# A change to a kernel

A Trainium2 kernel in Tile. Each change is traced through the code before it is run; then its result is given, and at the end why.

## The inputs

From the reference program:

~~~python
kernel_name = 'mk_decoder_preln_d1_seqx_r4_49a13c'
~~~

The reference program's inputs, by name, type and shape:

~~~text
x: float32 [16, 256, 256]
ctx_1024: float32 [16, 256, 256]
mask_1x1xSxS2_ik0: int32 [1, 1, 256, 256]
L0_attn_Wq: float32 [256, 256]
L0_attn_Wk: float32 [256, 256]
L0_attn_Wv: float32 [256, 256]
L0_attn_Wb: float32 [256, 4]
L0_attn_wq_conv: float32 [256, 4]
L0_attn_wk_conv: float32 [256, 4]
L0_attn_wv_conv: float32 [256, 4]
L0_attn_fir_long: float32 [4, 64, 64]
L0_attn_fir_short: float32 [4, 64, 5]
L0_attn_Wg1: float32 [272, 256]
L0_attn_bg1: float32 [256]
L0_attn_Wg2: float32 [256, 4]
L0_attn_bg2: float32 [4]
L0_attn_logit_temp: float32 [1]
L0_attn_conv_res_logit: float32 [4]
L0_attn_Wres: float32 [256, 4]
L0_attn_bres: float32 [4]
L0_attn_Wog1: float32 [264, 128]
L0_attn_bog1: float32 [128]
L0_attn_Wog2: float32 [128, 1]
L0_attn_bog2: float32 [1]
L0_attn_norm_w: float32 [64]
L0_attn_Wo: float32 [256, 256]
L0_xattn_Wq: float32 [256, 256]
L0_xattn_Wk: float32 [256, 256]
L0_xattn_Wv: float32 [256, 256]
L0_xattn_Wo: float32 [256, 256]
L0_ffn_clip_x: float32 [1]
L0_ffn_clip_down: float32 [1]
L0_ffn_w_gate: float32 [704, 256]
L0_ffn_w_up: float32 [704, 256]
L0_ffn_w_down: float32 [256, 704]
~~~

## The kernel

This version passes the check below. Parts that the changes do not touch are left out, as marked.

~~~python
from contextlib import ExitStack
import numpy as np
import concourse.bass as bass
import concourse.tile as tile
from concourse import bass_isa, mybir
from concourse._compat import with_exitstack
F32 = mybir.dt.float32
BF16 = mybir.dt.bfloat16
I32 = mybir.dt.int32
AF = mybir.ActivationFunctionType
ALU = mybir.AluOpType
AX = mybir.AxisListType
DRAM = bass.MemoryType.DRAM
P = 128
B, L, D = 16, 256, 256
NT = B * L // P
NG = 4
NGR = NT // NG
H, DH = 4, 64
NU = NG * H
XH, XD = 16, 16
KL, KS = 64, 5
IFF = 704
NI = 6
GSTAT = 16
CHG = 16
MAGIC = 12582912.0
RSQRT0 = float(0x5F3759DF)
QMAX = 127.0
EPS = 1e-5
MASKED = 3.0e38
UW = P * P + P
C_ID, C_UP, C_BLK, C_PAR, C_YM, C_EYE, N_CONST = 0, 128, 256, 258, 260, 292, 548
def const_matrices():
    p, f = np.arange(P)[:, None], np.arange(P)[None, :]
    half = np.stack([p[:, 0] // DH == e for e in range(2)], axis=1)
    par = np.stack([-0.25 * ((p[:, 0] % 32) // XD == e) for e in range(2)], axis=1)
    ymask = (p % 32 >= 16) & (f[:, :32] < 16)
    eye = np.broadcast_to(np.eye(16).reshape(1, 256), (P, 256))
    return np.concatenate([p == f, p <= f, half, par, ymask, eye], axis=1).astype(np.float32)
@with_exitstack
def decoder_kernel(ctx: ExitStack, tc: tile.TileContext, a: dict, out: bass.AP, dbg=None):
    nc = tc.nc
    dbg = dbg or {}
    def mm(o, lhsT, rhs, start=True, stop=True, **kw):
        nc.tensor.matmul(o, lhsT=lhsT, rhs=rhs, start=start, stop=stop, **kw)
    st_q = nc.gpsimd
    psum = ctx.enter_context(tc.tile_pool(name="psum", bufs=8, space=bass.MemoryType.PSUM))
    def bank(dtype=F32):
        return psum.tile([P, 512 if dtype == F32 else 1024], dtype, tag="bank", name="bank")
    def rows(name, n):
        return bass.AP(a[name].tensor, 0, [[0, P], [1, n]])
    def new(pool, shape, tag, dtype=F32, bufs=None):
        return pool.tile(shape, dtype, tag=tag, name=tag, bufs=bufs)
    cpool = ctx.enter_context(tc.tile_pool(name="const", bufs=1))
    dpool = ctx.enter_context(tc.tile_pool(name="dram", bufs=1, space=DRAM))
    cm = new(cpool, [P, N_CONST], "cm")
    nc.sync.dma_start(cm, a["consts"])
    ident = cm[:, C_ID : C_ID + P]
    upper = cm[:, C_UP : C_UP + P]
    blk2 = cm[:, C_BLK : C_BLK + 2]
    hpar = cm[:, C_PAR : C_PAR + 2]
    ymask = cm[:, C_YM : C_YM + 32]
    eye16 = cm[:, C_EYE : C_EYE + 256]
    ident16 = new(cpool, [P, P], "ident16", BF16)
    nc.vector.tensor_copy(ident16, ident)
    def wide(ap, n):
        return ap.unsqueeze(2).to_broadcast([ap.shape[0], ap.shape[1], n])
    def every(ap, n):
        return ap.unsqueeze(1).to_broadcast([ap.shape[0], n, ap.shape[1]])
    def heads_of(ap):
        return ap.rearrange("p n (h d) -> p (n h) d", d=DH)
    def rsqrt(pool, x, tag):
        n = x.shape[1]
        w = new(pool, [P, n], tag + "w")
        y = new(pool, [P, n], tag + "y")
        nc.vector.tensor_scalar(w.bitcast(I32), x.bitcast(I32), 1, None, ALU.arith_shift_right)
        nc.vector.tensor_scalar(y.bitcast(I32), w.bitcast(I32), -1.0, RSQRT0, ALU.mult, ALU.add)
        for _ in range(3):
            nc.vector.tensor_tensor(w, y, y, ALU.mult)
            nc.vector.scalar_tensor_tensor(w, w, -0.5, x, ALU.mult, ALU.mult)
            nc.vector.scalar_tensor_tensor(y, w, 1.5, y, ALU.add, ALU.mult)
        return y
    def layernorm(pool, dst, src, tag):
        n = src.shape[1]
        mv = new(pool, [P, n, 2], tag + "mv")
        for i in range(n):
            st = new(pool, [P, 6], tag + "st", bufs=4)
            nc.vector.bn_stats(st, src[:, i, :])
            nc.vector.bn_aggr(mv[:, i, :], st)
        e = new(pool, [P, n], tag + "e")
        nc.vector.tensor_scalar(e, mv[:, :, 1], EPS, None, ALU.add)
        r = rsqrt(pool, e, tag)
        for i in range(n):
            nc.vector.tensor_scalar(
                dst[:, i, :], src[:, i, :], mv[:, i, 0:1], r[:, i : i + 1], ALU.subtract, ALU.mult
            )
    def to_channels(src, n):
        halves = []
        for c in range(2):
            ps = bank()
            for i in range(n):
                nc.tensor.transpose(ps[:, i * P : (i + 1) * P], src[:, i, c * P : (c + 1) * P], ident)
            halves.append(ps)
        return halves
    x_t = a["x"].rearrange("b (s p) d -> p (b s) d", p=P)
    out_t = out.rearrange("b (s p) d -> p (b s) d", p=P)
    v_d = dbg.get("v_d") or new(dpool, [NT, P, D], "v_d")
    long_d = dbg.get("long_d") or new(dpool, [NT, P, D], "long_d")
    short_d = dbg.get("short_d") or new(dpool, [NT, P, D], "short_d")
    hT_d = [new(dpool, [P, 2, NG * P], f"hT_d{g}") for g in range(NGR)]
    dlt_d = [dbg["dlt_d"][g] if dbg else new(dpool, [P, NG, D], f"dlt_d{g}") for g in range(NGR)]
    x2_d = [dbg["x2_d"][g] if dbg else new(dpool, [P, NG, D], f"x2_d{g}") for g in range(NGR)]
    xn_d = [new(dpool, [P, NG, D], f"xn_d{g}") for g in range(NGR)]
    rgate = new(cpool, [P, NT, H], "rgate")
    xmax = new(cpool, [P, NT], "xmax")
    s1 = ctx.enter_context(ExitStack())
    wp = s1.enter_context(tc.tile_pool(name="w1", bufs=1))
    a0 = s1.enter_context(tc.tile_pool(name="a0", bufs=2))
    a1 = s1.enter_context(tc.tile_pool(name="a1", bufs=1))
    sm = s1.enter_context(tc.tile_pool(name="sm", bufs=2))
    tp = s1.enter_context(tc.tile_pool(name="tp", bufs=2))
    proj = {}
    for name in ("v", "k", "q"):
        w = new(wp, [P, 2, D], "w" + name)
        nc.sync.dma_start(w, a[f"L0_attn_W{name}"].rearrange("(k p) o -> p k o", p=P))
        cw = new(wp, [P, 2, 4], "cw" + name)
        nc.sync.dma_start(cw, a[f"L0_attn_w{name}_conv"].rearrange("(k p) t -> p k t", p=P))
        proj[name] = w, cw
    wbr = new(wp, [P, 2, 2 * H], "wbr")
    nc.sync.dma_start(wbr[:, :, :H], a["L0_attn_Wb"].rearrange("(k p) o -> p k o", p=P))
    nc.sync.dma_start(wbr[:, :, H:], a["L0_attn_Wres"].rearrange("(k p) o -> p k o", p=P))
    bbr = new(wp, [P, 2 * H], "bbr")
    nc.vector.memset(bbr[:, :H], 0.0)
    nc.sync.dma_start(bbr[:, H:], rows("L0_attn_bres", H))
    def project(name, hT, dst):
        w, cw = proj[name]
        for m in range(2):
            ps = bank()
            for k in range(2):
                mm(ps, w[:, k, m * P : (m + 1) * P], hT[:, k, :], k == 0, k == 1)
            nc.scalar.activation(dst[:, m, :], ps, AF.Copy, scale=cw[:, m, 3:4])
            src = ps.rearrange("p (b t) -> p b t", b=2)
            acc = dst[:, m, :].rearrange("p (b t) -> p b t", b=2)
            for d in range(1, 4):
                nc.vector.scalar_tensor_tensor(
                    acc[:, :, d:], src[:, :, : L - d], cw[:, m, 3 - d : 4 - d], acc[:, :, d:], ALU.mult, ALU.add
                )
        nc.scalar.activation(dst, dst, AF.Silu)
    def stage_a0(g):
        tl = slice(NG * g, NG * (g + 1))
        xt = new(a0, [P, NG, D], "xt")
        nc.sync.dma_start(xt, x_t[:, tl, :])
        layernorm(sm, xt, xt, "ln1")
        hT = new(a0, [P, 2, NG * P], "hT0")
        for c, ps in enumerate(to_channels(xt, NG)):
            nc.scalar.copy(hT[:, c, :], ps)
        st_q.dma_start(hT_d[g], hT)
        vT = new(a0, [P, 2, NG * P], "vT", bufs=1)
        project("v", hT, vT)
        v = new(a0, [P, NG, D], "v0", bufs=1)
        for i in range(2):
            ps = bank().rearrange("p (s d) -> p s d", s=2)
            for s in range(2):
                t = 2 * i + s
                for c in range(2):
                    nc.tensor.transpose(ps[:, s, c * P : (c + 1) * P], vT[:, c, t * P : (t + 1) * P], ident)
            nc.scalar.copy(v[:, 2 * i : 2 * i + 2, :], ps)
        st_q.dma_start(v_d[tl].rearrange("n p d -> p n d"), v)
    QC = 4 * CHG
    vshift = []
    for j in range(2):
        t = new(tp, [P, NT, QC], f"vshift{j}", bufs=1)
        nc.gpsimd.memset(t[:DH, 0::2, :], 0.0)
        vshift.append(t)
    def stage_fir(q, pair):
        cs = slice(q * QC, (q + 1) * QC)
        if pair == 0:
            vn = new(tp, [P, NT, QC], "vn", bufs=1)
            nc.sync.dma_start(vn, v_d.rearrange("n p d -> p n d")[:, :, cs])
            vs = vshift[q % 2]
            nc.sync.dma_start(vs[:DH, 1::2, :], v_d[0::2, DH:, cs].rearrange("n p d -> p n d"))
            nc.sync.dma_start(vs[DH:, :, :], v_d[:, :DH, cs].rearrange("n p d -> p n d"))
            stage_fir.v = vn, vs
        vn, vs = stage_fir.v
        for name, dst in (("fir_long", long_d), ("fir_short", short_d)):
            o = new(tp, [P, NT, 2 * CHG], "firout", bufs=2)
            for e in range(2):
                tz = new(tp, [P, 64, CHG], "tz", bufs=3)
                nc.sync.dma_start(tz, a[name][q * 4 + pair * 2 + e])
                ps = bank().rearrange("p (c n) -> p c n", c=CHG)
                for i in range(CHG):
                    ch = (pair * 2 + e) * CHG + i
                    mm(ps[:DH, i, :], tz[:, :, i], vs[:, :, ch])
                    mm(ps[DH:, i, :], tz[:, :, i], vn[:, :, ch])
                nc.scalar.copy(o[:, :, e * CHG : (e + 1) * CHG], ps.rearrange("p c n -> p n c"))
            c0 = q * QC + pair * 2 * CHG
            st_q.dma_start(dst[:, :, c0 : c0 + 2 * CHG].rearrange("n p d -> p n d"), o)
    NBUF = 2
    u_d, u64s = [], []
    zero = new(wp, [P, NU * 32], "zero")
    nc.gpsimd.memset(zero, 0.0)
    for j in range(NBUF):
        t = new(dpool, [NU, P, 32], f"u_d{j}")
        nc.sync.dma_start(t.rearrange("u p f -> p u f"), zero.rearrange("p (u f) -> p u f", u=NU))
        u_d.append(t)
        t = new(a1, [P, NU, 64], f"u64_{j}")
        nc.gpsimd.memset(t, 0.0)
        u64s.append(t)
    def stage_a1(g):
        tl = slice(NG * g, NG * (g + 1))
        hT = new(a1, [P, 2, NG * P], "hT", bufs=1)
        nc.sync.dma_start(hT, hT_d[g])
        v = new(a1, [P, NG, D], "v", bufs=2)
        nc.sync.dma_start(v, v_d[tl].rearrange("n p d -> p n d"))
        ps = bank()[:, : NG * 2 * H].rearrange("p (s o) -> p s o", s=NG)
        for t in range(NG):
            for k in range(2):
                mm(ps[:, t, :], hT[:, k, t * P : (t + 1) * P], wbr[:, k, :], k == 0, k == 1)
        z = new(sm, [P, NG, 2 * H], "zbr")
        nc.vector.tensor_tensor(z, ps, every(bbr, NG), ALU.add)
        e1 = new(sm, [P, NG, 2 * H], "e1")
        nc.scalar.activation(e1, z, AF.Tanh, scale=0.5)
        nc.vector.tensor_scalar(e1, e1, 1.0, 0.5, ALU.add, ALU.mult)
        nc.vector.tensor_copy(rgate[:, tl, :], e1[:, :, H:])
        nc.vector.tensor_scalar(e1, e1, 1.0e-25, None, ALU.max)
        nc.vector.reciprocal(e1[:, :, :H], e1[:, :, :H])
        kT = new(a1, [P, 2, NG * P], "kT", bufs=1)
        qT = new(a1, [P, 2, NG * P], "qT", bufs=2)
        pn = bank()[:, : 2 * NU].rearrange("p (j n) -> p j n", j=2)
        for j, (name, t_) in enumerate((("k", kT), ("q", qT))):
            project(name, hT, t_)
            sq = new(a1, [P, 2, NG * P], "th", bufs=1)
            nc.scalar.activation(sq, t_, AF.Square)
            for t in range(NG):
                for c in range(2):
                    o = t * H + 2 * c
                    mm(pn[:, j, o : o + 2], sq[:, c, t * P : (t + 1) * P], blk2)
        w3 = new(sm, [P, 3, NU], "w3")
        ib = e1[:, :, :H]
        nc.vector.tensor_scalar(w3[:, 0, :], pn[:, 1, :], 1e-6, None, ALU.add)
        nc.vector.scalar_tensor_tensor(
            w3[:, 1, :].rearrange("p (s o) -> p s o", s=NG), pn[:, 0, :].rearrange("p (s o) -> p s o", s=NG), 1e-6, ib,
            ALU.add, ALU.mult,
        )
        nc.vector.tensor_copy(w3[:, 2, :].rearrange("p (s o) -> p s o", s=NG), ib)
        y3 = rsqrt(sm, w3.rearrange("p j n -> p (j n)"), "y3").rearrange("p (j n) -> p j n", j=3)
        rq, ck, sb = y3[:, 0, :], y3[:, 1, :], y3[:, 2, :]
        vv = v
        nc.gpsimd.tensor_tensor(heads_of(vv), heads_of(v), wide(sb, DH), ALU.mult)
        kk = new(a1, [P, NG, D], "kk", bufs=2)
        for i in range(2):
            ps = bank().rearrange("p (s d) -> p s d", s=2)
            for s in range(2):
                t = 2 * i + s
                for c in range(2):
                    nc.tensor.transpose(ps[:, s, c * P : (c + 1) * P], kT[:, c, t * P : (t + 1) * P], ident)
            nc.vector.tensor_tensor(
                heads_of(kk[:, 2 * i : 2 * i + 2, :]), heads_of(ps), wide(ck[:, 8 * i : 8 * i + 8], DH), ALU.mult
            )
        kkT = new(a1, [P, 2, NG * P], "kkT", bufs=2)
        for c, ps in enumerate(to_channels(kk, NG)):
            nc.scalar.copy(kkT[:, c, :], ps)
        ng = new(a1, [P, NU, P], "ng", bufs=2)
        at = new(a1, [P, NU, P], "at", bufs=2)
        for i in range(2):
            for par in range(2):
                pr = slice(par * DH, (par + 1) * DH)
                us = slice(par * 8 + i * 4, par * 8 + i * 4 + 4)
                ps = bank().rearrange("p (u t) -> p u t", u=4)
                for s in range(2):
                    for c in range(2):
                        kc = kkT[pr, c, (2 * i + s) * P : (2 * i + s + 1) * P]
                        mm(ps[:, 2 * s + c, :], kc, kc)
                nc.scalar.mul(ng[:, us, :], ps, -1.0)
        g_d = new(dpool, [NU * UW], "g_d", bufs=2)
        st_q.dma_start(bass.AP(g_d.tensor, g_d.offset, [[P, P], [UW, NU], [1, P]]), ng)
        ar = new(a1, [P, 16, 16], "ar", bufs=2)
        st_q.dma_start(ar, bass.AP(g_d.tensor, g_d.offset, [[UW // 8, P], [P, 16], [1, 16]]))
        for i in range(2):
            for par in range(2):
                pr = slice(par * DH, (par + 1) * DH)
                us = slice(par * 8 + i * 4, par * 8 + i * 4 + 4)
                ps = bank().rearrange("p (u t) -> p u t", u=4)
                for s in range(2):
                    for c in range(2):
                        ts = slice((2 * i + s) * P, (2 * i + s + 1) * P)
                        mm(ps[:, 2 * s + c, :], kkT[pr, c, ts], qT[pr, c, ts])
                nc.vector.tensor_tensor(at[:, us, :], ps, every(upper, 4), ALU.mult)
        x16 = new(a1, [P, 16, 16], "x16", bufs=2)
        nc.vector.tensor_copy(x16.rearrange("p r i -> p (r i)"), eye16)
        up = new(a1, [P, 16, 16], "up", bufs=2)
        for j in range(15):
            n = 15 - j
            shape = [P, j + 1, n]
            t = up.rearrange("p r i -> p (r i)")[:, : (j + 1) * n].rearrange("p (r i) -> p r i", i=n)
            nc.vector.tensor_tensor(
                t,
                x16[:, : j + 1, j : j + 1].to_broadcast(shape),
                ar[:, j : j + 1, j + 1 :].to_broadcast(shape),
                ALU.mult,
            )
            nc.vector.tensor_tensor(x16[:, : j + 1, j + 1 :], x16[:, : j + 1, j + 1 :], t, ALU.add)
        ud = u_d[g % NBUF]
        for e in range(2):
            st_q.dma_start(
                bass.AP(ud.tensor, ud.offset + e * (16 * 32 + 16), [[1024, 4 * NU], [32, 16], [1, 16]]), x16[e::2]
            )
        u32 = new(a1, [P, NU, 32], "u32", bufs=2)
        st_q.dma_start(u32, ud.rearrange("u p f -> p u f"))
        t32 = new(a1, [P, NU, 32], "t32", bufs=2)
        nc.vector.transpose(t32.rearrange("p u f -> p (u f)"), u32.rearrange("p u f -> p (u f)"))
        ps = bank().rearrange("p (u f) -> p u f", u=NU)
        for u in range(NU):
            for q in range(4):
                qs = slice(32 * q, 32 * q + 32)
                mm(ps[qs, u, :], ng[qs, u, qs], t32[qs, u, :])
        y4 = new(a1, [P, NU, 32], "y4", bufs=2)
        nc.vector.tensor_tensor(y4, ps, every(ymask, NU), ALU.mult)
        ps = bank().rearrange("p (u f) -> p u f", u=NU)
        for u in range(NU):
            for q in range(4):
                qs = slice(32 * q, 32 * q + 32)
                mm(ps[qs, u, :], u32[qs, u, :], y4[qs, u, :])
        nc.vector.tensor_tensor(t32, t32, ps, ALU.add)
        u64 = u64s[g % NBUF]
        for q in range(4):
            qs, o = slice(32 * q, 32 * q + 32), 32 * (q % 2)
            nc.vector.transpose(u64[qs, :, o : o + 32], t32[qs])
        ps = bank().rearrange("p (u f) -> p u f", u=NU)
        for u in range(NU):
            for hf in range(2):
                qa, qb = slice(64 * hf, 64 * hf + 32), slice(64 * hf + 32, 64 * hf + 64)
                mm(ps[qb, u, :], ng[qa, u, qb], t32[qa, u, :])
        y5 = new(a1, [P, NU, 32], "y5", bufs=1)
        for hf in range(2):
            qb = slice(64 * hf + 32, 64 * hf + 64)
            nc.scalar.copy(y5[qb], ps[qb])
        ps = bank().rearrange("p (u f) -> p u f", u=NU)
        for u in range(NU):
            for hf in range(2):
                qa, qb = slice(64 * hf, 64 * hf + 32), slice(64 * hf + 32, 64 * hf + 64)
                mm(ps[qa, u, :], u64[qb, u, 32:], y5[qb, u, :])
        for hf in range(2):
            qa = slice(64 * hf, 64 * hf + 32)
            nc.vector.transpose(u64[qa, :, 32:], ps[qa])
        dlt = new(a1, [P, 2, 2, H, DH], "dlt", bufs=1)
        vv5 = vv.rearrange("p (b s) (c e d) -> p b s c e d", b=2, c=2, e=2)
        rq4 = rq.rearrange("p (b s h) -> p b s h", b=2, s=2)
        state = None
        lo, hi = slice(0, DH), slice(DH, P)
        chains = [(b, h, b * H + h, (h % 2) * DH, h // 2) for b in range(2) for h in range(H)]
        for s in range(2):
            def unit(b, h):
                return (h % 2) * 8 + (2 * b + s) * 2 + h // 2
            def tok(b):
                return slice((2 * b + s) * P, (2 * b + s + 1) * P)
            if s == 0:
                r = vv.rearrange("p (b s) (h d) -> p b s h d", b=2, d=DH)[:, :, 0]
            else:
                r = new(a1, [P, 2, H, DH], "r", bufs=1)
                r5 = r.rearrange("p b (c e) d -> p b c e d", e=2)
                for par in range(2):
                    pr = slice(par * DH, (par + 1) * DH)
                    ps = bank()[:, : 4 * DH].rearrange("p (b c d) -> p b c d", b=2, c=2)
                    for b in range(2):
                        for c in range(2):
                            mm(ps[:, b, c, :], kkT[pr, c, tok(b)], state[pr, b, c, :])
                    nc.vector.tensor_tensor(r5[:, :, :, par], vv5[:, :, 1, :, par], ps, ALU.subtract)
            ps = bank().rearrange("p (j d) -> p j d", j=8)
            for hs in (lo, hi):
                for b, h, j, *_ in chains:
                    mm(ps[hs, j, :], u64[hs, unit(b, h), :], r[hs, b, h, :])
            y = new(a1, [P, 8, DH], "y", bufs=2)
            nc.scalar.copy(y, ps)
            ps = bank().rearrange("p (j d) -> p j d", j=8)
            for b, h, j, *_ in chains:
                mm(ps[hi, j, :], ng[lo, unit(b, h), DH:], y[lo, j, :])
            az = new(a1, [P, 8, DH], "az", bufs=1)
            nc.scalar.copy(az[hi], ps[hi])
            ps = bank().rearrange("p (j d) -> p j d", j=8)
            for b, h, j, *_ in chains:
                mm(ps[hi, j, :], u64[hi, unit(b, h), :], az[hi, j, :])
            nc.vector.tensor_tensor(y[hi], y[hi], ps[hi], ALU.add)
            if s == 0:
                ps = bank()[:, : 4 * DH].rearrange("p (b c d) -> p b c d", b=2, c=2)
                for b, h, j, p0, c in chains:
                    mm(ps[p0 : p0 + DH, b, c, :], kk[:, 2 * b, h * DH : (h + 1) * DH], y[:, j, :])
                state = new(a1, [P, 2, 2, DH], "state", bufs=2)
                nc.scalar.copy(state, ps)
                ps = bank().rearrange("p (b h d) -> p b h d", b=2, h=H)
                for b, h, j, *_ in chains:
                    mm(ps[:, b, h, :], at[:, unit(b, h), :], y[:, j, :])
                nc.vector.tensor_tensor(
                    dlt[:, :, 0], ps, rq4[:, :, 0, :].unsqueeze(3).to_broadcast([P, 2, H, DH]), ALU.mult
                )
            else:
                d5 = dlt[:, :, 1].rearrange("p b (c e) d -> p b c e d", e=2)
                r5 = rq4[:, :, 1, :].rearrange("p b (c e) -> p b c e", e=2)
                for par in range(2):
                    pr = slice(par * DH, (par + 1) * DH)
                    ps = bank()[:, : 4 * DH].rearrange("p (b c d) -> p b c d", b=2, c=2)
                    for b in range(2):
                        for c in range(2):
                            h = 2 * c + par
                            mm(ps[:, b, c, :], qT[pr, c, tok(b)], state[pr, b, c, :], True, False)
                            mm(ps[:, b, c, :], at[:, unit(b, h), :], y[:, b * H + h, :], False, True)
                    nc.vector.tensor_tensor(
                        d5[:, :, :, par], ps, r5[:, :, :, par].unsqueeze(3).to_broadcast([P, 2, 2, DH]), ALU.mult
                    )
        st_q.dma_start(dlt_d[g], dlt.rearrange("p b s h d -> p (b s) (h d)"))
    for g in range(NGR):
        stage_a0(g)
    for g in range(NGR):
        stage_a1(g)
        stage_fir(g // 2, g % 2)
    s1.close()
    def quantise(dst, tmp, src, r):
        nc.vector.tensor_scalar(tmp, src, r, QMAX, ALU.mult, ALU.min)
        nc.vector.tensor_scalar(tmp, tmp, -QMAX - 1.0, MAGIC, ALU.max, ALU.add)
        nc.vector.tensor_scalar(dst, tmp, MAGIC, None, ALU.subtract)
    fpool = ctx.enter_context(tc.tile_pool(name="ffn", bufs=1))
    wgT = new(fpool, [P, 2, IFF], "wgT", BF16)
# ... lines 424 to 428 left out
    full = IFF // P
    s2 = ctx.enter_context(ExitStack())
    w5c = ExitStack()
    w5 = w5c.enter_context(tc.tile_pool(name="w5", bufs=2))
    def row_scales(sc, r, raw):
        nc.vector.tensor_reduce(sc, raw, AX.X, ALU.max, apply_absolute_value=True)
        nc.vector.tensor_scalar(sc, sc, 1.0 / QMAX, None, ALU.mult)
        nc.vector.reciprocal(r, sc)
    for j, (name, wT) in enumerate((("L0_ffn_w_gate", wgT), ("L0_ffn_w_up", wuT))):
        for i in range(NI):
            n = min(P, IFF - i * P)
# ... lines 440 to 446 left out
            for c in range(2):
                nc.tensor.transpose(ps[:, c, :n], wq[:n, c * P : (c + 1) * P], ident16[:n, :n])
            nc.scalar.copy(wT[:, :, i * P : i * P + n], ps[:, :, :n])
    sdc = new(fpool, [P, 2], "sdc")
    for c in range(2):
# ... lines 452 to 457 left out
        ps = bank(BF16)[:, : NI * P].rearrange("p (i t) -> p i t", i=NI)
        for i in range(NI):
            n = min(P, IFF - i * P)
            nc.tensor.transpose(ps[:n, i, :], wq[:, i * P : i * P + n], ident16)
        nc.scalar.copy(wdT[:, :full, c * P : (c + 1) * P], ps[:, :full, :])
        nc.scalar.copy(wdT[: IFF - full * P, full, c * P : (c + 1) * P], ps[: IFF - full * P, full, :])
        dg = new(w5, [P, P], "dg")
        nc.vector.tensor_scalar(dg, ident, sdc[:, c : c + 1], None, ALU.mult)
        nc.gpsimd.partition_all_reduce(sd[:, c * P : (c + 1) * P], dg, P, bass_isa.ReduceOp.add)
    w5c.close()
    w3p = s2.enter_context(tc.tile_pool(name="w3", bufs=1))
    m1 = s2.enter_context(tc.tile_pool(name="m1", bufs=1))
    m2 = s2.enter_context(tc.tile_pool(name="m2", bufs=2))
# ... lines 471 to 511 left out
    nc.vector.reciprocal(static, static)
    def head_stats(srcs, tag):
        n = len(srcs)
        m = n * NG * H
        bn = new(m1, [P, m, 6], tag + "bn")
        ab = new(m2, [P, n, NG], tag + "ab")
        for j, src in enumerate(srcs):
            for i, hd in enumerate(range(NG * H)):
                nc.vector.bn_stats(bn[:, j * NG * H + i, :], heads_of(src)[:, hd, :])
            junk = new(m1, [P, D], "junk", bufs=2)
            for i in range(NG):
                nc.scalar.activation(junk, src[:, i, :], AF.Abs, accum_out=ab[:, j, i : i + 1])
        me, mo, de, do = bn[:, :, 1], bn[:, :, 4], bn[:, :, 2], bn[:, :, 5]
        q = new(m1, [P, n * NG, 3, H], tag + "q")
        def kind(k):
            return q[:, :, k, :]
        def by(ap):
            return ap.rearrange("p (n h) -> p n h", h=H)
        t = new(m1, [P, m], tag + "t")
        sqs = new(m2, [P, m], tag + "sqs")
        eng = nc.gpsimd
        eng.tensor_tensor(t, me, mo, ALU.subtract)
        eng.tensor_tensor(t, t, t, ALU.mult)
# ... lines 535 to 543 left out
        nc.vector.tensor_reduce(q1.rearrange("p n t k -> p (n t) k"), q, AX.X, ALU.add)
        st = new(m2, [P, NG, n, 4], tag + "st")
        for k, (src, scale) in enumerate(
            ((q1[:, :, :, 0], 0.5 / H), (q1[:, :, :, 1], 1.0 / D), (ab, 1.0 / D), (q1[:, :, :, 2], 1.0 / H))
        ):
            nc.vector.tensor_scalar(st[:, :, :, k].rearrange("p t n -> p n t"), src, scale, None, ALU.mult)
        return st, sqs
    def over_tokens(st, n):
        ps = bank()
        for i in range(NG):
            nc.tensor.transpose(ps[:n, i * P : (i + 1) * P], st[:, i, :], ident)
        t = new(m2, [n, NG * P], f"st{n}")
        nc.vector.tensor_copy(t, ps[:n, :])
        return t
    def stage_c(g):
        tl = slice(g * NG, (g + 1) * NG)
        loaded = {}
        for name, src in (("xt", x_t[:, tl, :]), ("dlt", dlt_d[g])):
            t = new(m2, [P, NG, D], name)
            nc.sync.dma_start(t, src)
            loaded[name] = t
        for name, src in (("v", v_d), ("lng", long_d), ("short", short_d)):
            t = new(m2, [P, NG, D], name)
            nc.sync.dma_start(t, src[tl].rearrange("n p d -> p n d"))
            loaded[name] = t
        hT = new(m2, [P, 2, NG * P], "hTc", bufs=1)
        nc.sync.dma_start(hT, hT_d[g])
        xt, dlt, v, lng, short = (loaded[n] for n in ("xt", "dlt", "v", "lng", "short"))
        gst, _ = head_stats([short, lng, dlt, v], "g")
        gstT = over_tokens(gst.rearrange("p t n k -> p t (n k)"), GSTAT)
        gT = new(m1, [P, 2, NG * P], "gT")
        for m in range(2):
            ps = bank()
            mc = slice(m * P, (m + 1) * P)
            for k in range(2):
                mm(ps, wg1[:, k, mc], hT[:, k, :], k == 0, False)
            mm(ps, wg1s[:, mc], gstT, False, True)
            nc.scalar.activation(gT[:, m, :], ps, AF.Gelu, bias=bg1[:, m : m + 1])
        ps = bank()[:, : NG * 4].rearrange("p (n k) -> p n k", n=NG)
# ... lines 583 to 585 left out
        pr = new(m2, [P, NG, 4], "pr")
# ... lines 587 to 599 left out
        cs = new(m2, [P, NG, H], "cs")
# ... lines 601 to 616 left out
        ps = bank()
# ... lines 618 to 621 left out
        nc.scalar.activation(ogT, ps, AF.Gelu, bias=bog1)
        ps = bank()[:, :NG]
# ... lines 624 to 626 left out
        nc.scalar.activation(og, ps, AF.Exp, bias=nbog2, scale=-1.0)
# ... lines 628 to 638 left out
        for c, ps in enumerate(to_channels(o, NG)):
# ... lines 640 to 651 left out
    w4 = s2.enter_context(tc.tile_pool(name="w4", bufs=1))
    c2 = s2.enter_context(tc.tile_pool(name="c2", bufs=2))
    c3 = s2.enter_context(tc.tile_pool(name="c3", bufs=3))
# ... lines 655 to 668 left out
    def stage_d(b, xr):
# ... lines 670 to 673 left out
        ps = bank().rearrange("p (c t) -> p c t", c=2)
# ... lines 675 to 679 left out
        QT = new(c2, [P, 2, 2, L], "QT")
        KT = new(c2, [P, 2, L], "KT")
        ps = bank().rearrange("p (m t) -> p m t", m=2)
# ... lines 683 to 685 left out
        for par in range(2):
            nc.scalar.activation(QT[:, par], ps, AF.Copy, scale=hpar[:, par : par + 1])
        ps = bank().rearrange("p (m t) -> p m t", m=2)
# ... lines 689 to 692 left out
        V = vaugs[b % len(vaugs)]
        ps = bank().rearrange("p (s d) -> p s d", s=2)
# ... lines 695 to 757 left out
        ps = bank().rearrange("p (c t) -> p c t", c=2)
# ... lines 759 to 763 left out
        ps = bank().rearrange("p (s d) -> p s d", s=2)
# ... lines 765 to 781 left out
    s2.close()
    def act_scale(maxes, clip, name):
        m = new(fpool, [P, 1], name + "m")
        nc.vector.tensor_reduce(m, maxes, AX.X, ALU.max)
# ... lines 786 to 797 left out
    hpool = ctx.enter_context(tc.tile_pool(name="hff", bufs=1))
# ... lines 799 to 802 left out
    e2 = ctx.enter_context(tc.tile_pool(name="e2", bufs=2))
# ... lines 804 to 810 left out
        ps = bank(BF16).rearrange("p (c t) -> p c t", c=2)
# ... lines 812 to 815 left out
    TB = 512
# ... lines 817 to 857 left out
_AS_GIVEN = [
# ... lines 859 to 864 left out
]
def toeplitz(taps):
    k = taps.shape[1]
    padded = np.zeros((D, P + 63), taps.dtype)
    padded[:, 63 : 63 + k] = taps[:, ::-1]
    lag = 127 + np.arange(64)[None, :] - np.arange(P)[:, None]
    tz = padded[:, lag].reshape(D // CHG, CHG, P, 64)
    return np.ascontiguousarray(tz.transpose(0, 2, 3, 1))
def laid_out(inputs):
    arrays = {n: np.ascontiguousarray(inputs[n]) for n in _AS_GIVEN}
    arrays["ctxT"] = np.ascontiguousarray(np.asarray(inputs["ctx_1024"]).reshape(B * L, D).T)
    for n in "qkvo":
        arrays[f"xW{n}"] = np.ascontiguousarray(np.asarray(inputs[f"L0_xattn_W{n}"]).T)
    arrays["fir_long"] = toeplitz(np.asarray(inputs["L0_attn_fir_long"]).reshape(D, KL))
    arrays["fir_short"] = toeplitz(np.asarray(inputs["L0_attn_fir_short"]).reshape(D, KS))
    arrays["consts"] = const_matrices()
    return arrays
def kernel(**inputs):
# ... lines 883 to 886 left out
    aps = {
        n: nc.dram_tensor(n, v.shape, mybir.dt.from_np(v.dtype), kind="ExternalInput").ap() for n, v in arrays.items()
    }
    out = nc.dram_tensor("out", (B, L, D), F32, kind="ExternalOutput").ap()
# ... lines 891 to 895 left out
~~~

## The check

Each version is built for the chip and then run in the instruction-level simulator with its race detector on. The run must end, and the outputs must be finite and agree with the reference within bounds. A version can fail by a data race, a semaphore race, a deadlock, NaN or inf, wrong values, a read of memory that it has not written, or a refusal by the build. The simulator fills memory that was never written with NaN and refuses most reads of bytes that still belong to an earlier tile. Tile gives a tile its slot at its first write; tiles of one tag take their slots in the order in which the code first writes them, while other ready work may be reordered; a deadlock over slots is found when the kernel is built.

## Change 1, to the kernel above

~~~diff
--- before.py
+++ after.py
@@ -118,7 +118,7 @@
     wp = s1.enter_context(tc.tile_pool(name="w1", bufs=1))
     a0 = s1.enter_context(tc.tile_pool(name="a0", bufs=2))
     a1 = s1.enter_context(tc.tile_pool(name="a1", bufs=1))
-    sm = s1.enter_context(tc.tile_pool(name="sm", bufs=2))
+    sm = s1.enter_context(tc.tile_pool(name="sm", bufs=5))
     tp = s1.enter_context(tc.tile_pool(name="tp", bufs=2))
     proj = {}
     for name in ("v", "k", "q"):
@@ -146,18 +146,43 @@
                 nc.vector.scalar_tensor_tensor(
                     acc[:, :, d:], src[:, :, : L - d], cw[:, m, 3 - d : 4 - d], acc[:, :, d:], ALU.mult, ALU.add
                 )
+            yield
         nc.scalar.activation(dst, dst, AF.Silu)
+    def together(*its):
+        its = list(its)
+        while its:
+            for it in list(its):
+                if next(it, its) is its:
+                    its.remove(it)
+    def parts(it, n):
+        while True:
+            first = next(it, it)
+            if first is it:
+                return
+            def part():
+                yield
+                for _ in range(n - 1):
+                    if next(it, it) is it:
+                        return
+                    yield
+            yield part()
+    def chain(*its):
+        for it in its:
+            yield from it
     def stage_a0(g):
         tl = slice(NG * g, NG * (g + 1))
         xt = new(a0, [P, NG, D], "xt")
         nc.sync.dma_start(xt, x_t[:, tl, :])
         layernorm(sm, xt, xt, "ln1")
+        yield
         hT = new(a0, [P, 2, NG * P], "hT0")
         for c, ps in enumerate(to_channels(xt, NG)):
             nc.scalar.copy(hT[:, c, :], ps)
+            yield
         st_q.dma_start(hT_d[g], hT)
         vT = new(a0, [P, 2, NG * P], "vT", bufs=1)
-        project("v", hT, vT)
+        yield from project("v", hT, vT)
+        yield
         v = new(a0, [P, NG, D], "v0", bufs=1)
         for i in range(2):
             ps = bank().rearrange("p (s d) -> p s d", s=2)
@@ -166,36 +191,34 @@
                 for c in range(2):
                     nc.tensor.transpose(ps[:, s, c * P : (c + 1) * P], vT[:, c, t * P : (t + 1) * P], ident)
             nc.scalar.copy(v[:, 2 * i : 2 * i + 2, :], ps)
+            yield
         st_q.dma_start(v_d[tl].rearrange("n p d -> p n d"), v)
-    QC = 4 * CHG
+    QC = 2 * CHG
     vshift = []
     for j in range(2):
         t = new(tp, [P, NT, QC], f"vshift{j}", bufs=1)
         nc.gpsimd.memset(t[:DH, 0::2, :], 0.0)
         vshift.append(t)
-    def stage_fir(q, pair):
+    def stage_fir(q):
         cs = slice(q * QC, (q + 1) * QC)
-        if pair == 0:
-            vn = new(tp, [P, NT, QC], "vn", bufs=1)
-            nc.sync.dma_start(vn, v_d.rearrange("n p d -> p n d")[:, :, cs])
-            vs = vshift[q % 2]
-            nc.sync.dma_start(vs[:DH, 1::2, :], v_d[0::2, DH:, cs].rearrange("n p d -> p n d"))
-            nc.sync.dma_start(vs[DH:, :, :], v_d[:, :DH, cs].rearrange("n p d -> p n d"))
-            stage_fir.v = vn, vs
-        vn, vs = stage_fir.v
+        vn = new(tp, [P, NT, QC], "vn", bufs=2)
+        nc.sync.dma_start(vn, v_d.rearrange("n p d -> p n d")[:, :, cs])
+        vs = vshift[q % 2]
+        nc.sync.dma_start(vs[:DH, 1::2, :], v_d[0::2, DH:, cs].rearrange("n p d -> p n d"))
+        nc.sync.dma_start(vs[DH:, :, :], v_d[:, :DH, cs].rearrange("n p d -> p n d"))
         for name, dst in (("fir_long", long_d), ("fir_short", short_d)):
-            o = new(tp, [P, NT, 2 * CHG], "firout", bufs=2)
+            o = new(tp, [P, NT, QC], "firout", bufs=2)
             for e in range(2):
                 tz = new(tp, [P, 64, CHG], "tz", bufs=3)
-                nc.sync.dma_start(tz, a[name][q * 4 + pair * 2 + e])
+                nc.sync.dma_start(tz, a[name][q * 2 + e])
                 ps = bank().rearrange("p (c n) -> p c n", c=CHG)
                 for i in range(CHG):
-                    ch = (pair * 2 + e) * CHG + i
-                    mm(ps[:DH, i, :], tz[:, :, i], vs[:, :, ch])
-                    mm(ps[DH:, i, :], tz[:, :, i], vn[:, :, ch])
+                    mm(ps[:DH, i, :], tz[:, :, i], vs[:, :, e * CHG + i])
+                    mm(ps[DH:, i, :], tz[:, :, i], vn[:, :, e * CHG + i])
+                    if i % 8 == 7:
+                        yield
                 nc.scalar.copy(o[:, :, e * CHG : (e + 1) * CHG], ps.rearrange("p c n -> p n c"))
-            c0 = q * QC + pair * 2 * CHG
-            st_q.dma_start(dst[:, :, c0 : c0 + 2 * CHG].rearrange("n p d -> p n d"), o)
+            st_q.dma_start(dst[:, :, cs].rearrange("n p d -> p n d"), o)
     NBUF = 2
     u_d, u64s = [], []
     zero = new(wp, [P, NU * 32], "zero")
@@ -207,12 +230,11 @@
         t = new(a1, [P, NU, 64], f"u64_{j}")
         nc.gpsimd.memset(t, 0.0)
         u64s.append(t)
-    def stage_a1(g):
+    def delta_1(g, st):
         tl = slice(NG * g, NG * (g + 1))
         hT = new(a1, [P, 2, NG * P], "hT", bufs=1)
         nc.sync.dma_start(hT, hT_d[g])
-        v = new(a1, [P, NG, D], "v", bufs=2)
-        nc.sync.dma_start(v, v_d[tl].rearrange("n p d -> p n d"))
+        yield
         ps = bank()[:, : NG * 2 * H].rearrange("p (s o) -> p s o", s=NG)
         for t in range(NG):
             for k in range(2):
@@ -226,12 +248,13 @@
         nc.vector.tensor_scalar(e1, e1, 1.0e-25, None, ALU.max)
         nc.vector.reciprocal(e1[:, :, :H], e1[:, :, :H])
         kT = new(a1, [P, 2, NG * P], "kT", bufs=1)
-        qT = new(a1, [P, 2, NG * P], "qT", bufs=2)
+        qT = new(a1, [P, 2, NG * P], "qT", bufs=4)
         pn = bank()[:, : 2 * NU].rearrange("p (j n) -> p j n", j=2)
         for j, (name, t_) in enumerate((("k", kT), ("q", qT))):
-            project(name, hT, t_)
+            yield from project(name, hT, t_)
             sq = new(a1, [P, 2, NG * P], "th", bufs=1)
             nc.scalar.activation(sq, t_, AF.Square)
+            yield
             for t in range(NG):
                 for c in range(2):
                     o = t * H + 2 * c
@@ -245,10 +268,8 @@
         )
         nc.vector.tensor_copy(w3[:, 2, :].rearrange("p (s o) -> p s o", s=NG), ib)
         y3 = rsqrt(sm, w3.rearrange("p j n -> p (j n)"), "y3").rearrange("p (j n) -> p j n", j=3)
-        rq, ck, sb = y3[:, 0, :], y3[:, 1, :], y3[:, 2, :]
-        vv = v
-        nc.gpsimd.tensor_tensor(heads_of(vv), heads_of(v), wide(sb, DH), ALU.mult)
-        kk = new(a1, [P, NG, D], "kk", bufs=2)
+        ck = y3[:, 1, :]
+        kk = new(a1, [P, NG, D], "kk", bufs=4)
         for i in range(2):
             ps = bank().rearrange("p (s d) -> p s d", s=2)
             for s in range(2):
@@ -258,11 +279,12 @@
             nc.vector.tensor_tensor(
                 heads_of(kk[:, 2 * i : 2 * i + 2, :]), heads_of(ps), wide(ck[:, 8 * i : 8 * i + 8], DH), ALU.mult
             )
-        kkT = new(a1, [P, 2, NG * P], "kkT", bufs=2)
+            yield
+        kkT = new(a1, [P, 2, NG * P], "kkT", bufs=4)
         for c, ps in enumerate(to_channels(kk, NG)):
             nc.scalar.copy(kkT[:, c, :], ps)
-        ng = new(a1, [P, NU, P], "ng", bufs=2)
-        at = new(a1, [P, NU, P], "at", bufs=2)
+            yield
+        ng = new(a1, [P, NU, P], "ng", bufs=4)
         for i in range(2):
             for par in range(2):
                 pr = slice(par * DH, (par + 1) * DH)
@@ -273,23 +295,16 @@
                         kc = kkT[pr, c, (2 * i + s) * P : (2 * i + s + 1) * P]
                         mm(ps[:, 2 * s + c, :], kc, kc)
                 nc.scalar.mul(ng[:, us, :], ps, -1.0)
+                yield
         g_d = new(dpool, [NU * UW], "g_d", bufs=2)
         st_q.dma_start(bass.AP(g_d.tensor, g_d.offset, [[P, P], [UW, NU], [1, P]]), ng)
-        ar = new(a1, [P, 16, 16], "ar", bufs=2)
-        st_q.dma_start(ar, bass.AP(g_d.tensor, g_d.offset, [[UW // 8, P], [P, 16], [1, 16]]))
-        for i in range(2):
-            for par in range(2):
-                pr = slice(par * DH, (par + 1) * DH)
-                us = slice(par * 8 + i * 4, par * 8 + i * 4 + 4)
-                ps = bank().rearrange("p (u t) -> p u t", u=4)
-                for s in range(2):
-                    for c in range(2):
-                        ts = slice((2 * i + s) * P, (2 * i + s + 1) * P)
-                        mm(ps[:, 2 * s + c, :], kkT[pr, c, ts], qT[pr, c, ts])
-                nc.vector.tensor_tensor(at[:, us, :], ps, every(upper, 4), ALU.mult)
-        x16 = new(a1, [P, 16, 16], "x16", bufs=2)
+        st.update(qT=qT, kk=kk, kkT=kkT, ng=ng, y3=y3, g_d=g_d)
+    def delta_2(g, st):
+        ar = new(a1, [P, 16, 16], "ar", bufs=1)
+        st_q.dma_start(ar, bass.AP(st["g_d"].tensor, st["g_d"].offset, [[UW // 8, P], [P, 16], [1, 16]]))
+        x16 = new(a1, [P, 16, 16], "x16", bufs=1)
         nc.vector.tensor_copy(x16.rearrange("p r i -> p (r i)"), eye16)
-        up = new(a1, [P, 16, 16], "up", bufs=2)
+        up = new(a1, [P, 16, 16], "up", bufs=1)
         for j in range(15):
             n = 15 - j
             shape = [P, j + 1, n]
@@ -301,27 +316,39 @@
                 ALU.mult,
             )
             nc.vector.tensor_tensor(x16[:, : j + 1, j + 1 :], x16[:, : j + 1, j + 1 :], t, ALU.add)
+            if j % 3 == 2:
+                yield
         ud = u_d[g % NBUF]
         for e in range(2):
             st_q.dma_start(
                 bass.AP(ud.tensor, ud.offset + e * (16 * 32 + 16), [[1024, 4 * NU], [32, 16], [1, 16]]), x16[e::2]
             )
-        u32 = new(a1, [P, NU, 32], "u32", bufs=2)
+    def delta_3(g, st):
+        tl = slice(NG * g, NG * (g + 1))
+        qT, kkT, ng, y3 = st["qT"], st["kkT"], st["ng"], st["y3"]
+        ud = u_d[g % NBUF]
+        u32 = new(a1, [P, NU, 32], "u32", bufs=1)
         st_q.dma_start(u32, ud.rearrange("u p f -> p u f"))
-        t32 = new(a1, [P, NU, 32], "t32", bufs=2)
+        yield
+        t32 = new(a1, [P, NU, 32], "t32", bufs=1)
+        vv = new(a1, [P, NG, D], "vv", bufs=2)
+        nc.sync.dma_start(vv, v_d[tl].rearrange("n p d -> p n d"))
+        nc.gpsimd.tensor_tensor(heads_of(vv), heads_of(vv), wide(y3[:, 2, :], DH), ALU.mult)
         nc.vector.transpose(t32.rearrange("p u f -> p (u f)"), u32.rearrange("p u f -> p (u f)"))
         ps = bank().rearrange("p (u f) -> p u f", u=NU)
         for u in range(NU):
             for q in range(4):
                 qs = slice(32 * q, 32 * q + 32)
                 mm(ps[qs, u, :], ng[qs, u, qs], t32[qs, u, :])
-        y4 = new(a1, [P, NU, 32], "y4", bufs=2)
+        yield
+        y4 = new(a1, [P, NU, 32], "y4", bufs=1)
         nc.vector.tensor_tensor(y4, ps, every(ymask, NU), ALU.mult)
         ps = bank().rearrange("p (u f) -> p u f", u=NU)
         for u in range(NU):
             for q in range(4):
                 qs = slice(32 * q, 32 * q + 32)
                 mm(ps[qs, u, :], u32[qs, u, :], y4[qs, u, :])
+        yield
         nc.vector.tensor_tensor(t32, t32, ps, ALU.add)
         u64 = u64s[g % NBUF]
         for q in range(4):
@@ -332,6 +359,7 @@
             for hf in range(2):
                 qa, qb = slice(64 * hf, 64 * hf + 32), slice(64 * hf + 32, 64 * hf + 64)
                 mm(ps[qb, u, :], ng[qa, u, qb], t32[qa, u, :])
+        yield
         y5 = new(a1, [P, NU, 32], "y5", bufs=1)
         for hf in range(2):
             qb = slice(64 * hf + 32, 64 * hf + 64)
@@ -341,9 +369,27 @@
             for hf in range(2):
                 qa, qb = slice(64 * hf, 64 * hf + 32), slice(64 * hf + 32, 64 * hf + 64)
                 mm(ps[qa, u, :], u64[qb, u, 32:], y5[qb, u, :])
+        yield
         for hf in range(2):
             qa = slice(64 * hf, 64 * hf + 32)
             nc.vector.transpose(u64[qa, :, 32:], ps[qa])
+        yield
+        at = new(a1, [P, NU, P], "at", bufs=2)
+        for i in range(2):
+            for par in range(2):
+                pr = slice(par * DH, (par + 1) * DH)
+                us = slice(par * 8 + i * 4, par * 8 + i * 4 + 4)
+                ps = bank().rearrange("p (u t) -> p u t", u=4)
+                for s in range(2):
+                    for c in range(2):
+                        ts = slice((2 * i + s) * P, (2 * i + s + 1) * P)
+                        mm(ps[:, 2 * s + c, :], kkT[pr, c, ts], qT[pr, c, ts])
+                nc.vector.tensor_tensor(at[:, us, :], ps, every(upper, 4), ALU.mult)
+                yield
+        st.update(vv=vv, u64=u64, at=at)
+    def delta_4(g, st):
+        qT, kk, kkT, ng, vv, u64, at = (st[n] for n in ("qT", "kk", "kkT", "ng", "vv", "u64", "at"))
+        rq = st["y3"][:, 0, :]
         dlt = new(a1, [P, 2, 2, H, DH], "dlt", bufs=1)
         vv5 = vv.rearrange("p (b s) (c e d) -> p b s c e d", b=2, c=2, e=2)
         rq4 = rq.rearrange("p (b s h) -> p b s h", b=2, s=2)
@@ -371,23 +417,29 @@
             for hs in (lo, hi):
                 for b, h, j, *_ in chains:
                     mm(ps[hs, j, :], u64[hs, unit(b, h), :], r[hs, b, h, :])
-            y = new(a1, [P, 8, DH], "y", bufs=2)
+            y = new(a1, [P, 8, DH], "y", bufs=1)
+            yield
             nc.scalar.copy(y, ps)
+            yield
             ps = bank().rearrange("p (j d) -> p j d", j=8)
             for b, h, j, *_ in chains:
                 mm(ps[hi, j, :], ng[lo, unit(b, h), DH:], y[lo, j, :])
+            yield
             az = new(a1, [P, 8, DH], "az", bufs=1)
             nc.scalar.copy(az[hi], ps[hi])
             ps = bank().rearrange("p (j d) -> p j d", j=8)
             for b, h, j, *_ in chains:
                 mm(ps[hi, j, :], u64[hi, unit(b, h), :], az[hi, j, :])
+            yield
             nc.vector.tensor_tensor(y[hi], y[hi], ps[hi], ALU.add)
             if s == 0:
                 ps = bank()[:, : 4 * DH].rearrange("p (b c d) -> p b c d", b=2, c=2)
                 for b, h, j, p0, c in chains:
                     mm(ps[p0 : p0 + DH, b, c, :], kk[:, 2 * b, h * DH : (h + 1) * DH], y[:, j, :])
-                state = new(a1, [P, 2, 2, DH], "state", bufs=2)
+                state = new(a1, [P, 2, 2, DH], "state", bufs=1)
+                yield
                 nc.scalar.copy(state, ps)
+                yield
                 ps = bank().rearrange("p (b h d) -> p b h d", b=2, h=H)
                 for b, h, j, *_ in chains:
                     mm(ps[:, b, h, :], at[:, unit(b, h), :], y[:, j, :])
@@ -409,11 +461,21 @@
                         d5[:, :, :, par], ps, r5[:, :, :, par].unsqueeze(3).to_broadcast([P, 2, 2, DH]), ALU.mult
                     )
         st_q.dma_start(dlt_d[g], dlt.rearrange("p b s h d -> p (b s) (h d)"))
-    for g in range(NGR):
-        stage_a0(g)
-    for g in range(NGR):
-        stage_a1(g)
-        stage_fir(g // 2, g % 2)
+    stages = (delta_1, delta_2, delta_3, delta_4)
+    states = [{} for _ in range(NGR)]
+    firs = parts(chain(*(stage_fir(q) for q in range(D // QC))), 10)
+    for rnd in range(NGR + len(stages)):
+        its = []
+        for i in reversed(range(len(stages))):
+            g = rnd - 1 - i
+            if 0 <= g < NGR:
+                its.append(stages[i](g, states[g]))
+        if 2 * rnd < NGR:
+            its.append(chain(stage_a0(2 * rnd), stage_a0(2 * rnd + 1)))
+        else:
+            its.append(next(firs, iter(())))
+        together(*its)
+    together(*firs)
     s1.close()
     def quantise(dst, tmp, src, r):
         nc.vector.tensor_scalar(tmp, src, r, QMAX, ALU.mult, ALU.min)
~~~

### Trace

1. The hunks, in order.
- `sm`: bufs 2 to 5 (tags `ln1*`, `zbr`, `e1`, `w3`, `y3w`, `y3y`).
- `project` and `stage_a0` become generators. `together`, `parts` and `chain` are new.
- `QC` goes from 64 to 32. `vn` gets bufs 2, `vshift` halves in width, and `stage_fir(q)` loses `pair`.
- `stage_a1` splits into `delta_1` to `delta_4`, passing tiles through `st`. `qT`, `kk`, `kkT` and `ng` go from 2 to 4. `v` (2) becomes `vv` (2), loaded in `delta_3`.
- `ar`, `x16`, `up`, `u32`, `t32`, `y4`, `y` and `state` go from 2 to 1. `at` moves to `delta_3` and stays at 2.
- The driver runs 12 rounds of interleaved stages, with `firs` cut in parts of 10.

2. Driver order. NT = 4096/128 = 32 and NGR = 8. Round `rnd` takes stage i on g = rnd-1-i, and a0 runs groups 2·rnd and 2·rnd+1 for rnd 0 to 3. Is `hT_d[g]` written in the code before `delta_1(g)` reads it? Group 0 is written in round 0 and read in round 1; group 3 is written in round 1 and read in round 4; group 7 is written in round 3 and read in round 8. The FIR starts in round 4, after all eight a0 groups, so every row of `v_d` has its writer earlier. `delta_3(0)` reads `v_d` in round 3, and its rows come from round 0. The order is sound.

3. Generators. `next(it, its) is its` is true only on exhaustion, because each yield gives None. Could FIR work be lost? Each `stage_fir` yields 2·2·2 = 8 times, and eight of them give 64 yields. `parts` takes one step by `first`, then nine more. Six parts take 60; the seventh takes 4, then the final copy and store run as the generator ends. Rounds 4 to 10 cover that, and round 11 gets `iter(())`. The closing `together(*firs)` is empty. Nothing is dropped.

4. FIR indices. `a[name][q * 2 + e]` runs from 0 to 15, which matches D/CHG = 16. Channels are q·32 + e·16 + i. For q=0, e=0, i=0 the channel is 0; for q=7, e=1, i=15 it is 255. `ps` is [128,16,32], which is 512 fp32 or one bank. `vs[:DH, 0::2]` is zero from the memset, `vs[:DH, 1::2]` has 16 rows from `v_d[0::2, DH:, cs]`, and the other half comes from `v_d[:, :DH, cs]`. Every byte read has a writer, and Tile tracks the reuse of `vshift[q % 2]`.

5. PSUM slots. Do held banks across yields exceed 8? In code order, `delta_4` holds one (`ps` before its copy), `delta_3` one, `delta_2` none, and `delta_1` holds `pn` plus one, or two once `pn` is read. The a0 or FIR generator holds one or two. The sum stays at most 7, so executing in code order always finds a free slot.

6. Tile lifetimes over rounds. `qT(g)`, `kk`, `kkT` and `ng` are first written in round g+1 and last read in round g+4, where `delta_1(g+3)` writes its own: at most four live, four slots. `y3y` has four live in five slots. `vv` and `at` are written in round g+3 and read in g+4: two live, two slots. `g_d` is stored at the end of round g+1 and read at the start of `delta_2` in g+2. The bufs=1 tags (`u32`, `t32`, `y4`, `y`, `state`) begin and end inside one stage call, or are succeeded in code order. No slot cycle appears.

7. `u_d[g % 2]` and `u64s[g % 2]`. `u_d` is stored in round g+2, read in g+3 and rewritten in g+4. `u64` is written in g+3, read in g+4 and rewritten in g+5. The zeros of the untouched quadrants survive from the memsets. Each rewrite follows its reads in the code.

8. New operands. `vv` is scaled in place by `nc.gpsimd.tensor_tensor`, all in SBUF: `vv` and `y3[:, 2, :]`. The DMA write of `vv` precedes it. GpSimd touches no PSUM here, so this is legal.

9. SBUF space. The growth is large, so the pools open together before `s1.close()` are added per partition, in bytes.
- const: `cm` 2192, `ident16` 256, `rgate` 512, `xmax` 128: 3088.
- w1: three weights 6144, three `cw` 96, `wbr` 64, `bbr` 32, `zero` 2048: 8384.
- a0: `xt` 8192, `hT0` 8192, `vT` 4096, `v0` 4096: 24576.
- sm: 960 per set (four `ln1` tags at 32, two at 128, three at 192) times 5 = 4800, plus `ln1st` 128: 4928.
- tp: `vshift` 8192, `vn` 8192, `firout` 8192, `tz` 12288: 36864.

10. a1, the large pool.
- `u64` pair 8192, `hT` 4096, `kT` 4096, `th` 4096: 20480.
- `qT`, `kk`, `kkT` at 4 × 4096 each: 49152.
- `ng` is [128,16,128] fp32, 8192 each, four slots: 32768.
- `at` 16384, `vv` 8192: 24576.
- `ar`, `x16`, `up`: 3072. `u32`, `t32`, `y4`, `y5`: 8192.
- `dlt` 4096, `r` 2048, `y` 2048, `az` 2048, `state` 1024: 11264.
- Sum: 149504.

11. The total is 3088 + 8384 + 24576 + 4928 + 36864 + 149504 = 227344 bytes, or 222.0 KiB. The Trainium skill (SBUF — State Buffer) gives 224 KiB of active memory per partition, less a 16 KiB descriptor scratch, so about 208 KiB usable, 212992 bytes. The total is 14352 bytes over that.

12. Does the sum disagree with the passing kernel? Undoing the change: a1 loses 40960 for the four doubled tags and regains 12288 for the tags halved, a net of -28672; tp regains 8192 and sm loses 2880. That gives 227344 - 28672 + 8192 - 2880 = 203984 bytes, or 199.2 KiB, under 208 KiB. The count fits the passing code.

13. Could the pools overlap in address? `wp`, `a0`, `a1`, `sm` and `tp` are all entered on `s1` and close together at `s1.close()`, and const is open throughout. All are live at once, each tag reserving its bufs. The total would fit only if the scratch were usable too (229376), and the kernel does issue GpSimd DMAs through `st_q`, whose rings live there.

14. `act_scale`, `head_stats`, `kernel`, `stage_c` and `stage_d` are partly left out; they lie outside the changed scope or after `s1.close()`, and nothing is assumed of them.

15. Forecast. Order, indices, banks and tile lifetimes close. The finding that stands is the space: 222 KiB in pools open together against about 208 KiB usable, which is independent of schedule and met at build time. The remaining doubt is whether the builder's limit is exactly that figure. The build is expected to refuse the kernel for lack of SBUF.

Verdict before the run: the build refuses it (chance of passing: 11 in 100).

### Result

The version was refused by the build.

~~~text
ValueError: Not enough space for pool "tp" with 36 kb per partition, max_allocated=0 in MemoryType.SB. There was 21.8125 kb per partition left
  Pool allocated at kernel.py:122
  line 954, in kernel: decoder_kernel(tc, aps, out)
~~~

## Trying a fix

Steps 9 to 11 found this fault. Pool "tp" needs 36 kb (36864 bytes) and 21.8125 kb (22336) is left, so 14528 bytes are missing, 176 more than step 11's 14352. Four-slot `qT`, `kk`, `kkT` and `ng` must stay; stage-local `xt`, `hT0`, `firout` and `tz` can give slots.

~~~diff
--- before.py
+++ after.py
@@ -117,5 +117,5 @@
     s1 = ctx.enter_context(ExitStack())
     wp = s1.enter_context(tc.tile_pool(name="w1", bufs=1))
-    a0 = s1.enter_context(tc.tile_pool(name="a0", bufs=2))
+    a0 = s1.enter_context(tc.tile_pool(name="a0", bufs=1))
     a1 = s1.enter_context(tc.tile_pool(name="a1", bufs=1))
     sm = s1.enter_context(tc.tile_pool(name="sm", bufs=5))
@@ -208,7 +208,7 @@
         nc.sync.dma_start(vs[DH:, :, :], v_d[:, :DH, cs].rearrange("n p d -> p n d"))
         for name, dst in (("fir_long", long_d), ("fir_short", short_d)):
-            o = new(tp, [P, NT, QC], "firout", bufs=2)
+            o = new(tp, [P, NT, QC], "firout", bufs=1)
             for e in range(2):
-                tz = new(tp, [P, 64, CHG], "tz", bufs=3)
+                tz = new(tp, [P, 64, CHG], "tz", bufs=2)
                 nc.sync.dma_start(tz, a[name][q * 2 + e])
                 ps = bank().rearrange("p (c n) -> p c n", c=CHG)
~~~

Pool `a0` gives back 8192 bytes, so 30528 are left for `tp`, which now needs 28672; 1856 remain. `stage_a0` and `stage_fir` each run as one sequential chain, and each cut tile has its last use before its successor's first write in the code, so no slot cycle is added. The residual risk is a fault in the interleaved stages that the refusal hid, though the slot counts of step 6 hold on recount. Chance of passing: 88 in 100.

The patched version passed the check.

The run confirms that the freed slots fit and that the interleaved stages pass the simulator; the patched version was not run on a chip. The patch cures the shortage and keeps the change, giving up some of the overlap between successive `xt`, `hT0`, `firout` and `tz` tiles. "must stay" is too strong for `kk`, `kkT` and `ng`: counted by the yields of one round, `delta_4` last reads them in its steps 5, 7 and 9, and `delta_1` first writes their successors in its steps 8, 10 and 12, so three slots each would do in code order. Only `qT`, read in step 11 and written in step 5, needs four. This was not tested. `vn` at one slot is another place; the three cuts were not tested singly.

## Why change 1 failed

The rule is that pools open at the same time must fit together in a partition; it comes from the build's message and the memory size of step 11. `tp` is entered last on `s1`, and the pools opened before it fit but leave 21.8125 kb of the 36 kb it needs, so it is the pool refused. Before the change these lines were protected by two slots each for `qT`, `kk`, `kkT` and `ng`, which kept the sum at 203984 bytes.

On a chip. The build refuses this version, so no program exists and nothing reaches a chip.

The trace in hindsight. Steps 9 to 13 decided it, with the real cause.

Step 11's "14352 bytes over that" is false: the message makes it 176 bytes more. Padding `cm` from 2192 to 2208 would likely explain 16 of these; 160 stay unexplained by the printed code.

Step 1's "`sm`: bufs 2 to 5 (tags `ln1*`" is false for `ln1st`, which sets `bufs=4`; step 9 counts it rightly.

The message confirms step 9's count for `tp`. By the trace's count of the other pools it puts the builder's limit within 176 bytes of 208 KiB, which answers step 15's doubt about that figure. Step 14's "nothing is assumed of them" is too strong: step 9 sums only the printed tiles of `cpool`, which stays open to the end, so it takes the left-out lines to add none; the 160 bytes may lie there.

Steps 5 and 6 foresaw no bank or slot cycle, and the patched version, which keeps the interleaving, passed.

To carry over. When a change adds slots or enlarges tiles, as here for tiles that live across pipelined stages, add up the bytes of every pool open at once and compare the sum with about 208 KiB per partition.
